# Moving the expert output-bias rows from the key buffer to the near-key buffer, and reordering the Pool engine's per-batch work

A Trainium2 kernel in raw Bass, reviewed for correctness before it was run.

## The reference

~~~python
import numpy as np
import jax
import jax.numpy as jnp
def _softmax(x, axis=-1):
    return jax.nn.softmax(x, axis=axis)
def _gelu(x):
    return jax.nn.gelu(x, approximate=True)
def _silu(x):
    return jax.nn.silu(x)
def _sigmoid(x):
    return jax.nn.sigmoid(x)
def _layernorm(x, axis=-1, eps=1e-05):
    m = jnp.mean(x, axis=axis, keepdims=True)
    v = jnp.var(x, axis=axis, keepdims=True)
    return (x - m) / jnp.sqrt(v + eps)
def _scatter_add(tgt, idx, src, axis=0):
    return tgt.at[idx].add(src)
def _segment_sum(src, seg, n):
    return jax.ops.segment_sum(src, seg, n)
kernel_name = 'mk_prb_d1_jaxref_r8_5d59aa'
def setup_inputs(seed: int=0):
    np.random.seed(seed)
    _w = jnp.asarray
    def _L0_attn_setup():
        import jax, jax.numpy as jnp
        import numpy as np
        B, L, E, H, WINDOW = (4, 128, 128, 16, 4)
        D = E // H
        SCALING = D ** (-0.5)
        def _get_relative_embeddings(emb, length):
            pad_length = max(length - (WINDOW + 1), 0)
            if pad_length > 0:
                emb = jnp.pad(emb, ((0, 0), (pad_length, pad_length), (0, 0)))
            start = max(WINDOW + 1 - length, 0)
            return emb[:, start:start + 2 * length - 1]
        def _rel_to_abs(x):
            bh, length, _ = x.shape
            x = jnp.pad(x, ((0, 0), (0, 0), (0, 1)))
            xf = x.reshape(bh, length * 2 * length)
            xf = jnp.pad(xf, ((0, 0), (0, length - 1)))
            xfin = xf.reshape(bh, length + 1, 2 * length - 1)
            return xfin[:, :length, length - 1:]
        def _abs_to_rel(x):
            bh, length, _ = x.shape
            x = jnp.pad(x, ((0, 0), (0, 0), (0, length - 1)))
            xf = x.reshape(bh, length * (2 * length - 1))
            xf = jnp.pad(xf, ((0, 0), (length, 0)))
            xfin = xf.reshape(bh, length, 2 * length)
            return xfin[:, :, 1:]
        key = jax.random.key(seed)
        ks = jax.random.split(key, 12)
        s = E ** (-0.5)
        return {'hidden_states': jax.random.normal(ks[0], (B, L, E), dtype=jnp.float32), 'Wq': jax.random.normal(ks[1], (E, E), dtype=jnp.float32) * s, 'bq': jnp.zeros((E,), dtype=jnp.float32), 'Wk': jax.random.normal(ks[2], (E, E), dtype=jnp.float32) * s, 'bk': jnp.zeros((E,), dtype=jnp.float32), 'Wv': jax.random.normal(ks[3], (E, E), dtype=jnp.float32) * s, 'bv': jnp.zeros((E,), dtype=jnp.float32), 'Wo': jax.random.normal(ks[4], (E, E), dtype=jnp.float32) * s, 'bo': jnp.zeros((E,), dtype=jnp.float32), 'emb_rel_k': jax.random.normal(ks[5], (1, 2 * WINDOW + 1, D), dtype=jnp.float32) * SCALING, 'emb_rel_v': jax.random.normal(ks[6], (1, 2 * WINDOW + 1, D), dtype=jnp.float32) * SCALING}
    _L0_attn_in = _L0_attn_setup()
    def _L0_ffn_setup():
        import jax, jax.numpy as jnp
        import numpy as np
        TOPK = 2
        CAPACITY_FACTOR = 1.0
        EPS = 1e-06
        B, S, D = (4, 512, 128)
        E = 8
        SUB_H = 256 // E
        key = jax.random.key(seed)
        ks = jax.random.split(key, 7)
        x = jax.random.normal(ks[0], (B, S, D), dtype=jnp.float32)
        w_gate_w = jax.random.normal(ks[1], (D, E), dtype=jnp.float32) * 0.02
        w_gate_b = jnp.zeros((E,), jnp.float32)
        W1 = jax.random.normal(ks[2], (E, D, SUB_H), dtype=jnp.float32) * 0.02
        b1 = jnp.zeros((E, SUB_H), jnp.float32)
        W2 = jax.random.normal(ks[3], (E, SUB_H, D), dtype=jnp.float32) * 0.02
        b2 = jnp.zeros((E, D), jnp.float32)
        return {'x': x, 'w_gate_w': w_gate_w, 'w_gate_b': w_gate_b, 'W1': W1, 'b1': b1, 'W2': W2, 'b2': b2}
    _L0_ffn_in = _L0_ffn_setup()
    _d = {'L0_attn_hidden_states': _L0_attn_in['hidden_states'], 'L0_attn_Wq': _L0_attn_in['Wq'], 'L0_attn_bq': _L0_attn_in['bq'], 'L0_attn_Wk': _L0_attn_in['Wk'], 'L0_attn_bk': _L0_attn_in['bk'], 'L0_attn_Wv': _L0_attn_in['Wv'], 'L0_attn_bv': _L0_attn_in['bv'], 'L0_attn_Wo': _L0_attn_in['Wo'], 'L0_attn_bo': _L0_attn_in['bo'], 'L0_attn_emb_rel_k': _L0_attn_in['emb_rel_k'], 'L0_attn_emb_rel_v': _L0_attn_in['emb_rel_v'], 'L0_ffn_w_gate_w': _L0_ffn_in['w_gate_w'], 'L0_ffn_w_gate_b': _L0_ffn_in['w_gate_b'], 'L0_ffn_W1': _L0_ffn_in['W1'], 'L0_ffn_b1': _L0_ffn_in['b1'], 'L0_ffn_W2': _L0_ffn_in['W2'], 'L0_ffn_b2': _L0_ffn_in['b2']}
    _x0 = _d['L0_attn_hidden_states']
    _d['L0_attn_hidden_states'] = jax.random.normal(jax.random.fold_in(jax.random.key(seed), 1), (8, 512, 128), dtype=_x0.dtype)
    del _x0
    return _d
def reference(L0_attn_hidden_states, L0_attn_Wq, L0_attn_bq, L0_attn_Wk, L0_attn_bk, L0_attn_Wv, L0_attn_bv, L0_attn_Wo, L0_attn_bo, L0_attn_emb_rel_k, L0_attn_emb_rel_v, L0_ffn_w_gate_w, L0_ffn_w_gate_b, L0_ffn_W1, L0_ffn_b1, L0_ffn_W2, L0_ffn_b2):
    def _L0_attn_ref(hidden_states, Wq, bq, Wk, bk, Wv, bv, Wo, bo, emb_rel_k, emb_rel_v):
        import jax, jax.numpy as jnp
        import numpy as np
        B, L, E, H, WINDOW = (4, 128, 128, 16, 4)
        D = E // H
        SCALING = D ** (-0.5)
        def _get_relative_embeddings(emb, length):
            pad_length = max(length - (WINDOW + 1), 0)
            if pad_length > 0:
                emb = jnp.pad(emb, ((0, 0), (pad_length, pad_length), (0, 0)))
            start = max(WINDOW + 1 - length, 0)
            return emb[:, start:start + 2 * length - 1]
        def _rel_to_abs(x):
            bh, length, _ = x.shape
            x = jnp.pad(x, ((0, 0), (0, 0), (0, 1)))
            xf = x.reshape(bh, length * 2 * length)
            xf = jnp.pad(xf, ((0, 0), (0, length - 1)))
            xfin = xf.reshape(bh, length + 1, 2 * length - 1)
            return xfin[:, :length, length - 1:]
        def _abs_to_rel(x):
            bh, length, _ = x.shape
            x = jnp.pad(x, ((0, 0), (0, 0), (0, length - 1)))
            xf = x.reshape(bh, length * (2 * length - 1))
            xf = jnp.pad(xf, ((0, 0), (length, 0)))
            xfin = xf.reshape(bh, length, 2 * length)
            return xfin[:, :, 1:]
        bsz, tgt_len, _ = hidden_states.shape
        def shape(t):
            return t.reshape(bsz, tgt_len, H, D).transpose(0, 2, 1, 3).reshape(bsz * H, tgt_len, D)
        q = shape((hidden_states @ Wq + bq) * SCALING)
        k = shape(hidden_states @ Wk + bk)
        v = shape(hidden_states @ Wv + bv)
        src_len = k.shape[1]
        attn_weights = jnp.einsum('btd,bsd->bts', q, k)
        rel_k = _get_relative_embeddings(emb_rel_k, src_len)
        rel_logits = jnp.einsum('btd,md->btm', q, rel_k[0])
        attn_weights = attn_weights + _rel_to_abs(rel_logits)
        attn_probs = jax.nn.softmax(attn_weights, axis=-1)
        attn_output = jnp.einsum('bts,bsd->btd', attn_probs, v)
        rel_v = _get_relative_embeddings(emb_rel_v, src_len)
        rel_weights = _abs_to_rel(attn_probs)
        attn_output = attn_output + jnp.einsum('btm,md->btd', rel_weights, rel_v[0])
        out = attn_output.reshape(bsz, H, tgt_len, D).transpose(0, 2, 1, 3).reshape(bsz, tgt_len, E)
        return out @ Wo + bo
    def _L0_ffn_ref(x, w_gate_w, w_gate_b, W1, b1, W2, b2):
        import jax, jax.numpy as jnp
        import numpy as np
        TOPK = 2
        CAPACITY_FACTOR = 1.0
        EPS = 1e-06
        B, S, D = (4, 512, 128)
        E = 8
        SUB_H = 256 // E
        Bx, Sx, Dx = x.shape
        Ex = w_gate_b.shape[0]
        K = Sx // 2
        capacity = int(CAPACITY_FACTOR * Bx)
        gate_scores = jax.nn.softmax(x @ w_gate_w + w_gate_b, axis=-1)
        _, top_idx = jax.lax.top_k(gate_scores, TOPK)
        mask = jax.nn.one_hot(top_idx, Ex, dtype=gate_scores.dtype).sum(axis=-2)
        masked = gate_scores * mask
        denom = masked.sum(axis=0, keepdims=True) + EPS
        route = masked / denom * capacity
        route_eb = jnp.transpose(route, (2, 0, 1))
        _, seq_ids = jax.lax.top_k(route_eb, K)
        seq_ids = jnp.sort(seq_ids, axis=-1)
        xg = jax.vmap(lambda idx: jnp.take_along_axis(x, idx[..., None], axis=1))(seq_ids)
        h = jnp.einsum('ebkd,edh->ebkh', xg, W1) + b1[:, None, None, :]
        h = jax.nn.gelu(h, approximate=False)
        o = jnp.einsum('ebkh,ehd->ebkd', h, W2) + b2[:, None, None, :]
        flat_ids = (jnp.arange(Bx)[None, :, None] * Sx + seq_ids).reshape(-1)
        outs = jnp.zeros((Bx * Sx, Dx), x.dtype).at[flat_ids].add(o.reshape(-1, Dx))
        return outs.reshape(Bx, Sx, Dx)
    x = L0_attn_hidden_states
    xn = _layernorm(x, axis=-1)
    x = x + _L0_attn_ref(xn, L0_attn_Wq, L0_attn_bq, L0_attn_Wk, L0_attn_bk, L0_attn_Wv, L0_attn_bv, L0_attn_Wo, L0_attn_bo, L0_attn_emb_rel_k, L0_attn_emb_rel_v) + _L0_ffn_ref(xn, L0_ffn_w_gate_w, L0_ffn_w_gate_b, L0_ffn_W1, L0_ffn_b1, L0_ffn_W2, L0_ffn_b2)
    return x
_drawn_inputs = setup_inputs
def setup_inputs(seed=0):
    import zlib
    import numpy as np
    out = dict(_drawn_inputs(seed))
    spreads = {'L0_attn_bq': (0.0, 0.799),
     'L0_attn_bk': (0.0, 2.0),
     'L0_attn_bv': (0.0, 0.1),
     'L0_attn_bo': (0.0, 0.1),
     'L0_ffn_w_gate_b': (0.0, 0.1),
     'L0_ffn_b1': (0.0, 0.705),
     'L0_ffn_b2': (0.0, 0.1)}
    factors = {'L0_attn_emb_rel_k': 8.0, 'L0_attn_emb_rel_v': 8.0, 'L0_ffn_W1': 3.023}
    for name, (base, spread) in spreads.items():
        noise = np.random.default_rng([zlib.crc32(name.encode()), seed]).standard_normal(out[name].shape)
        drawn = base * np.exp(spread * noise) if base else spread * noise
        out[name] = jnp.asarray(drawn.astype(out[name].dtype))
    for name, factor in factors.items():
        out[name] = (out[name] * factor).astype(out[name].dtype)
    return out
~~~

## The kernel before

This version passed the check below.

Parts that the change does not touch are left out, as marked.

~~~python
import numpy as np
import concourse.bass as bass
from concourse import mybir
from contextlib import ExitStack
fp32 = mybir.dt.float32
bf16 = mybir.dt.bfloat16
int32 = mybir.dt.int32
ALU = mybir.AluOpType
ACT = mybir.ActivationFunctionType
AX = mybir.AxisListType
B, T, E, H = 8, 512, 128, 16
D = E // H
WINDOW = 4
J = 2 * WINDOW + 1
P = 128
TB = T // P
NEXP = 8
HID = 32
TOPK = 2
KEEP = T // 2
CAPACITY = float(B)
GATE_EPS = 1e-6
LN_EPS = 1e-5
SCALING = D ** -0.5
QUADS = 4
G = H // QUADS
UNITS = G * TB
NPROJ = 3 * E + NEXP
JH = J * H
PARTS = 3
QK_ROWS = PARTS * PARTS * D
C_ROW = QK_ROWS
BAND = P + 2 * WINDOW
NEG = -1e30
VW = 32
SEARCH_BITS = 31
TWO_ONES = 0x3F803F80
LATE = 4
FIRST_COLUMNS = (("ident", P), ("wcat", NPROJ), ("bqk", 2))
REST_COLUMNS = (("band", BAND), ("edge", 2 * JH), ("headmask", H), ("ek", J), ("ev", J * D),
                ("wo", E), ("earlier", NEXP * NEXP), ("batchmask", B), ("w1", NEXP * HID), ("b1", 2), ("w2", 2 * E), ("b2", E))
def build_program(nc, x_in, first_in, rest_in, brow_in, out):
    ctx = ExitStack()
    with ctx:
        def sb(name, shape, dt=fp32):
            return ctx.enter_context(nc.sbuf_tensor(name, shape, dt))
        def sem(name):
            return ctx.enter_context(nc.semaphore(name))
        def dram(name, shape, dt=fp32):
            return nc.dram_tensor(name, shape, dt, kind="Internal").ap()
        k_rows = dram("k_rows", [B, T + 2 * WINDOW, E])
        v_rows = dram("v_rows", [B, T + 2 * WINDOW, E])
        q_parts_dram = dram("q_parts_dram", [B, PARTS, D, H, T], bf16)
        xnT_dram = dram("xnT_dram", [B, P, T])
        k_parts_dram = dram("k_parts_dram", [B, PARTS, D, H, T], bf16)
        def columns(tensor, layout):
            views, c = [], 0
# ... lines 58 to 72 left out
        b2_rest = sb("b2_rest", [P, E])
        b2_parts = sb("b2_parts", [P, PARTS, E], bf16)
        zero_rows = sb("zero_rows", [2, G * T], bf16)
        one_col = sb("one_col", [P, 1])
# ... lines 77 to 82 left out
        shift = sb("shift", [P, B * TB])
        scores = sb("scores", [P, TB, B, NEXP])
        g_exp = sb("g_exp", [P, TB, NEXP])
        g_max = sb("g_max", [P, TB])
        g_sum = sb("g_sum", [P, TB])
        g_count = sb("g_count", [P, TB, NEXP])
        pair_gt = sb("pair_gt", [P, TB, NEXP, NEXP], bf16)
        pair_eq = sb("pair_eq", [P, TB, NEXP, NEXP], bf16)
        xn = sb("xn", [P, TB, E])
        xnT = sb("xnT", [P, T])
        nat = sb("nat", [P, TB, NPROJ])
        qT = sb("qT", [P, T])
        kT = sb("kT", [P, T])
        rest1 = sb("rest1", [P, T])
        q_parts = sb("q_parts", [P, PARTS, T], bf16)
        k_parts = sb("k_parts", [P, PARTS, T], bf16)
        Q = sb("Q", [P, QUADS, G, T], bf16)
        K = sb("K", [P, QUADS, G, T], bf16)
        vaug = sb("vaug", [P, QUADS, TB, G, D + 1])
        k_near = sb("k_near", [P, TB, J * E])
        v_near = sb("v_near", [P, TB, J * E])
        qk_prod = sb("qk_prod", [P, 2, J * E])
        pv_prod = sb("pv_prod", [P, J, E])
        near_qk = sb("near_qk", [P, TB, JH])
        rel = sb("rel", [P, TB, JH])
        near = sb("near", [P, TB, J, H])
        near_p = sb("near_p", [P, TB, J, H])
        near_v = sb("near_v", [P, TB, E])
        near_den = sb("near_den", [P, TB, H])
        neg_max = sb("neg_max", [P, 2, G, TB])
        neg_near = sb("neg_near", [P, TB, H])
        neg_c = sb("neg_c", [P, G, TB])
        c_parts = sb("c_parts", [P, 2, G, TB], bf16)
        c_used = sb("c_used", [P, TB, H])
        cT = sb("cT", [2 * UNITS, P], bf16)
        PT = sb("PT", [P, TB, G, T])
        pvT = sb("pvT", [P, T])
        o_raw = sb("o_raw", [P, TB, H, D + 1])
        den = sb("den", [P, TB, H])
        rden = sb("rden", [P, TB, H])
        o_nat = sb("o_nat", [P, TB, E])
        oT = sb("oT", [P, T])
        s_bank = [ctx.enter_context(nc.psum_tensor(f"s_bank{i}", [P, T], fp32)) for i in range(2)]
        st_bank = [ctx.enter_context(nc.psum_tensor(f"st_bank{i}", [P, T], fp32)) for i in range(2)]
        pv_bank = ctx.enter_context(nc.psum_tensor("pv_bank", [P, T], fp32))
        m0 = ctx.enter_context(nc.psum_tensor("m0", [P, T], fp32))
        m1 = ctx.enter_context(nc.psum_tensor("m1", [P, T], fp32))
        m2 = ctx.enter_context(nc.psum_tensor("m2", [P, T], fp32))
        m0_b = m0[:, :].bitcast(bf16)
        PT_flat = PT[:, :, :, :].rearrange("p a g t -> p (a g t)")
        zero_pad = PT_flat[0:WINDOW, 4096:4096 + B * E].rearrange("p (b e) -> p b e", e=E)
        brow = PT_flat[0:PARTS, 6144:6144 + NPROJ + E]
        xnT_all = Q[:, :, :, :].rearrange("p q g t -> p (q g t)").bitcast(fp32).rearrange("p (b t) -> p b t", t=T)
        b2_rows = K[:, :, :, :].rearrange("p q g t -> p (q g t)")[:, 0:B * PARTS * E].rearrange("p (b i e) -> p b i e", i=PARTS, e=E)
        g_hid = PT[:, :, :, :].rearrange("p a g t -> p (a g t)")[:, 0:4 * T].rearrange("p (i c t) -> p i c t", i=2, c=2)
        ffn_out = PT[:, :, :, :].rearrange("p a g t -> p (a g t)")[:, 4 * T:6 * T].rearrange("p (i n) -> p i n", i=2)
        gtmp = k_near[:, :, :].rearrange("p a n -> p (a n)")
        expert_rows = gtmp[:, 0:B * NEXP * HID // 2].bitcast(bf16).rearrange("p (n h) -> p n h", h=HID)
        SROW = B * NEXP
        srow = gtmp[0:SROW, B * NEXP * HID // 2:]
        equal = srow[:, 0:T]
        ones_t = srow[:, T:2 * T]
        order = srow[:, 2 * T:3 * T]
        picked = srow[:, 3 * T:4 * T]
        g_den = sb("g_den", [P, TB, NEXP])
        route = sb("route", [P, TB, SROW])
        route_rows = sb("route_rows", [SROW, T])
        above = sb("above", [SROW, T], bf16)
        small = sb("small", [SROW, 8])
        cand = sb("cand", [SROW, 1], int32)
        drop = sb("drop", [SROW, 1], int32)
        sel = sb("sel", [P, T], bf16)
        sel_m1 = sb("sel_m1", [P, T], bf16)
        names = ("x0_in x_rest_in first_in rest_in brow_in pads_written zero_pad_ready rows_set scaled masks_ready block_ready setup_pool bias_ready "
                 "stats0_ready stats_ready eps0_ready eps_ready pow0_ready pow_ready "
                 "xn_ready xnT_ps xnT_ready xnT_saved xnT_back xnT_back_first pv_clear nat_ps nat_ready qkT_ps qkT_ready split_ready parts_saved kv_saved "
                 "v_near_in qk_prod_ready near_qk_ready rel_ps rel_ready near_ready gates_ready vaug_ready "
                 "st_ps exp_ready s_ps max_ready pv_ps pvT_ready o_ps o_raw_ready c_ready cT_ps cT_ready "
                 "near_c_ready near_p_ready near_v_ready near_den_ready "
                 "o_ready oT_ps oT_ready wo_ps x_res_ready dve_step pool_step "
                 "g_shift_ready g_exp_ready route_ready route_ps route_kept sel_ready expert_rows_ready b2_parts_ready b2_rows_ready h_ps g_ready y_ps ffn_ready out_even out_odd").split()
        S = {n: sem(n) for n in names}
        packed = [sem(f"packed{q}") for q in range(QUADS)]
        c_rows_in = [sem(f"c_rows_in{q}") for q in range(QUADS)]
        k_near_in = [sem(f"k_near_in{half}") for half in range(2)]
        PACK_DMAS = 2 + PARTS
        block = ctx.enter_context(nc.Block())
        def wait(eng, s, value):
            if isinstance(value, int) and value <= 0:
                return
            eng.wait_ge(s, value)
        class Steps:
            def __init__(self, eng, s):
                self.eng, self.s, self.n = eng, s, 0
            def did(self, ins):
                ins.then_inc(self.s, 1)
                self.n = self.n + 1
            def settle(self):
                self.eng.wait_ge(self.s, self.n)
        def at(b):
            return slice(b, b + 1) if isinstance(b, int) else bass.ds(b, 1)
        def span(start, size):
            return slice(start, start + size) if isinstance(start, int) else bass.ds(start, size)
        def band_columns(blk):
            lo, hi = max(0, blk * P - WINDOW), min(T, (blk + 1) * P + WINDOW)
            m = lo - (blk * P - WINDOW)
            return slice(lo, hi), slice(m, m + hi - lo)
        @block.sync
        def _(sp):
            def load(dst, src, s):
# ... lines 193 to 235 left out
            def save_parts(b):
                for n, (dst, src) in enumerate(((q_parts_dram, q_parts), (k_parts_dram, k_parts))):
                    sp_wait(S["split_ready"], line(b, 2, n + 1))
                    for i in range(PARTS):
                        d = part(dst, b, i * E * T, E * T).rearrange("(d h t) -> h d t", h=H, t=T)
                        sp.dma_start(d, src[:, i, :]).then_inc(S["parts_saved"], 16)
            def pack(b, q, free):
                sp_wait(S["st_ps"], free)
                sp.dma_start(Q[C_ROW:C_ROW + 2, q, :, :].rearrange("p g t -> p (g t)"), zero_rows[:, :]).then_inc(packed[q], 16)
                sp_wait(S["parts_saved"], line(b, 16 * 2 * PARTS, 16 * 2 * PARTS))
                size, row = G * T, H * T
                src = part(q_parts_dram, b, q * size, size)
                src = bass.AP(tensor=src.tensor, offset=src.offset, ap=[[0, PARTS], [row, PARTS * D], [1, size]])
                dst = Q[0:QK_ROWS, q, :, :].rearrange("p g t -> p (g t)")
                sp.dma_start(dst, src).then_inc(packed[q], 16)
                for i in range(PARTS):
                    src = part(k_parts_dram, b, i * E * T + q * size, size)
                    src = bass.AP(tensor=src.tensor, offset=src.offset, ap=[[0, PARTS], [row, D], [1, size]])
                    dst = K[i * PARTS * D:(i + 1) * PARTS * D, q, :, :].rearrange("p g t -> p (g t)")
                    sp.dma_start(dst, src).then_inc(packed[q], 16)
            zero = (0, 0)
# ... lines 257 to 267 left out
            load_v_near(zero)
            def body(b, first, last):
                units = QUADS * UNITS
                nxt = after(b)
                if not first:
                    load_v_near(b)
                pack(b, 3, line(b, units))
                if not last:
                    save_xnT(nxt)
                    save_kv(nxt)
                    load_k_near(nxt)
                    save_parts(nxt)
                    for q in range(QUADS - 1):
                        pack(nxt, q, line(b, units, UNITS * (q + 1)))
                if last:
                    sp_wait(S["xnT_saved"], 16 * B)
                    for q in range(QUADS):
                        sp_wait(S["st_ps"], line(b, units, UNITS * (q + 1)))
                        sp.dma_start(xnT_all[:, 2 * q:2 * q + 2, :],
                                     xnT_dram[2 * q:2 * q + 2].rearrange("b p t -> p b t"))\
# ... lines 288 to 301 left out
        def _(pe):
# ... lines 303 to 319 left out
            def relative(b, n):
# ... lines 321 to 326 left out
                ins = pe.matmul(bank[:, 0:JH], qT[:, n * P:(n + 1) * P], ek_block[:, :, :].rearrange("p j h -> p (j h)"),
                                start=True, stop=not at_edge)
                if at_edge:
                    ins = pe.matmul(bank[:, 0:JH], ident[:, :], edge[:, n // (TB - 1), :], start=False, stop=True)
                ins.then_inc(S["rel_ps"], 1)
            def s_unit(b, q, u):
                if u == 0:
                    pe.wait_ge(packed[q], 16 * PACK_DMAS * (b + 1))
                done = QUADS * UNITS * b + UNITS * q + u
                wait(pe, S["max_ready"], done - 1)
                g, n = u // TB, u % TB
# ... lines 338 to 342 left out
            def st_unit(b, q, u):
                if u == 0:
                    pe.wait_ge(c_rows_in[q], 16 * (b + 1))
                done = QUADS * UNITS * b + UNITS * q + u
                wait(pe, S["exp_ready"], done - 1)
                n, g = u // G, u % G
# ... lines 349 to 351 left out
                pe.matmul(bank[:, cols], ident_b[:, :], band_b[:, mask], start=False, stop=True,
                          skip_group_check=True).then_inc(S["st_ps"], 1)
            def pv(b, q, n):
                pe.wait_ge(S["exp_ready"], QUADS * UNITS * b + UNITS * q + G * (n + 1))
                if n == 0:
                    pe.wait_ge(S["vaug_ready"], QUADS * b + q + 1)
# ... lines 358 to 373 left out
            def transpose_c(b, q):
                pe.wait_ge(S["c_ready"], QUADS * b + q + 1)
                wait(pe, S["o_raw_ready"], QUADS * b + q - 2)
                pe.transpose(m0_b[0:2 * UNITS, 0:P], c_parts[:, :, :, :].rearrange("p i g n -> p (i g n)"),
                             ident_b[:, :]).then_inc(S["cT_ps"], 1)
            def transpose_attn(b, bank_free):
# ... lines 380 to 404 left out
            for q in range(2):
                for u in range(UNITS):
                    s_unit(0, q, u)
                    if q == 1 and u == 1:
                        transpose_c(0, 0)
            def body(b, last):
                first = isinstance(b, int) and b == 0
                for q in range(QUADS):
                    for u in range(UNITS):
                        st_unit(b, q, u)
                        if u % G == 1:
                            if u >= G:
                                pv(b, q, u // G - 1)
                            elif q > 0:
                                pv(b, q - 1, TB - 1)
                            elif not first:
                                pv(b - 1, QUADS - 1, TB - 1)
                        if q < 2:
                            s_unit(b, q + 2, u)
                        elif not last:
                            s_unit(b + 1, q - 2, u)
                        if u == 8:
                            if q > 0:
                                transpose_o(b, q - 1)
                            elif not first:
                                transpose_o(b - 1, QUADS - 1)
                        if u == 3:
                            if q < QUADS - 1:
                                transpose_c(b, q + 1)
                            elif not last:
                                transpose_c(b + 1, 0)
                        if isinstance(b, int) and b == B - 2 and (q, u) == (2, 1):
                            pe.wait_ge(S["oT_ready"], b)
                            pe.wait_ge(S["route_ready"], 1)
                            for n in range(TB):
                                ins = pe.transpose(m1[0:B * NEXP, n * P:(n + 1) * P], route[:, n, :], ident[:, :])
                            ins.then_inc(S["route_ps"], 1)
                        if q == 0 and not last:
                            if u == 6:
                                transposes_xn(b + 1)
# ... lines 445 to 448 left out
                        if q == 1:
                            if not last and u in (3, 4, 7, 8):
                                relative(b + 1, (3, 4, 7, 8).index(u))
                            if not first and u == 10:
                                transpose_attn(b - 1, (lambda: pe.wait_ge(S["route_kept"], 1)) if last else
                                               lambda: pe.wait_ge(S["rel_ready"], TB * (b + 1) + 3))
                            if not first and u == 13:
                                project_out(b - 1, (lambda: pe.wait_ge(S["x_res_ready"], b - 1)) if last else
                                            (lambda: pe.wait_ge(S["rel_ready"], TB * (b + 1) + 4)))
            body(0, False)
# ... lines 459 to 465 left out
            def ffn_hidden(i):
                for half in range(2):
                    for c in range(2):
                        bank = h_bank[2 * half + c]
                        pe.matmul(bank[:, :], w1[:, c * P:(c + 1) * P],
                                  xnT_all[:, at(2 * i + half), :].rearrange("p o t -> p (o t)"), start=True, stop=False)
                        rows = expert_rows[:, span((2 * i + half) * NEXP + 4 * c, 4), :].rearrange("p e h -> p (e h)")
                        pe.matmul(bank[:, :], rows, sel_m1[:, :], start=False, stop=True).then_inc(S["h_ps"], 1)
            def ffn_sums(i):
                for half in range(2):
                    pe.wait_ge(S["g_ready"], 4 * i + 2 * half + 2)
                    if isinstance(i, int) and half == 0:
                        pe.wait_ge(S["b2_rows_ready"], PARTS)
                    wait(pe, S["ffn_ready"], 2 * i + half - 1)
                    for n in range(TB):
                        cols = slice(n * P, (n + 1) * P)
                        for c in range(2):
                            pe.matmul(y_bank[half][:, cols], g_hid[:, half, c, cols], w2[:, c, :],
                                      start=(c == 0), stop=False)
                        for k in range(PARTS):
                            ins = pe.matmul(y_bank[half][:, cols], sel[:, cols],
                                            b2_rows[:, at(2 * i + half), k, :].rearrange("p o e -> p (o e)"),
                                            start=False, stop=(k == PARTS - 1))
                    ins.then_inc(S["y_ps"], 1)
            pe.wait_ge(S["xnT_back_first"], 16)
# ... lines 491 to 506 left out
        def _(act):
# ... lines 508 to 527 left out
            def copy_qkT(b, n):
                act.wait_ge(S["qkT_ps"], 2 * b + n + 1)
                wait(act, S["split_ready"], 2 * b - 1 + n)
                wait(act, S["parts_saved"], 16 * 2 * PARTS * b)
                act.activation((q_parts, k_parts)[n][:, 0, :], (m1, m2)[n][:, :], ACT.Identity, bias=bqk[:, n:n + 1])
            def keep_qkT(b, n):
# ... lines 534 to 540 left out
            def exp_unit(b, q, u):
                done = QUADS * UNITS * b + UNITS * q + u
                act.wait_ge(S["st_ps"], done + 1)
                n, g = u // G, u % G
                if g == 0:
# ... lines 546 to 551 left out
            def copy_c(b, q):
                act.wait_ge(S["cT_ps"], QUADS * b + q + 1)
                if q > 0:
                    act.wait_ge(c_rows_in[q - 1], 16 * (b + 1))
                elif not (isinstance(b, int) and b == 0):
                    act.wait_ge(c_rows_in[QUADS - 1], 16 * b)
                act.activation(cT[:, :], m0_b[0:2 * UNITS, 0:P], ACT.Copy).then_inc(S["cT_ready"], 1)
                act.wait_ge(S["cT_ready"], QUADS * b + q + 1)
                act.dma_start(Q[C_ROW:C_ROW + 2, q, :, :], cT[:, :]).then_inc(c_rows_in[q], 16)
# ... lines 561 to 588 left out
            act.wait_ge(S["stats_ready"], 1)
            def body(b, last):
                first = isinstance(b, int) and b == 0
                for q in range(QUADS):
                    for u in range(UNITS):
                        exp_unit(b, q, u)
                        if u == 3:
                            if q > 0:
                                copy_pv(b, q - 1)
                            elif not first:
                                copy_pv(b - 1, QUADS - 1)
                        if u == 4:
                            if q < QUADS - 1:
                                copy_c(b, q + 1)
                            elif not last:
                                copy_c(b + 1, 0)
                        if q == 0 and not last:
                            if u < TB:
                                normalize(b + 1, (u,))
# ... lines 608 to 615 left out
                        if q == 1:
                            if not last and u in (3, 4, 7, 8):
                                copy_rel(b + 1, (3, 4, 7, 8).index(u))
                            if not first and u == 10:
                                copy_oT(b - 1)
                        if q == 2 and u == 6:
                            near_exp(b)
                        if q == 1 and u == 1 and not last:
                            gates_exp(b + 1)
            body(0, False)
# ... lines 626 to 643 left out
        def _(pool):
# ... lines 645 to 653 left out
            def near_products(b, n):
# ... lines 655 to 662 left out
                pool.tensor_tensor(halves[:, :, 0, :], halves[:, :, 0, :], halves[:, :, 1, :], ALU.add)\
                    .then_inc(S["qk_prod_ready"], 1)
            def fill_vaug(b, q):
                pool.wait_ge(S["nat_ready"], TB * (b + 1))
                wait(pool, S["pv_ps"], QUADS * TB * (b - 1) + TB * (q + 1))
# ... lines 668 to 672 left out
                ins.then_inc(S["vaug_ready"], 1)
            def near_values(b, n):
                pool.wait_ge(S["near_p_ready"], b + 1)
                own.settle()
# ... lines 677 to 690 left out
                for n in range(TB):
                    v4 = v_near[:, n, :].rearrange("p (j h d) -> p j h d", j=J, h=H)
                    e4 = ev[:, :].rearrange("p (j o d) -> p j o d", j=J, o=1).to_broadcast([P, J, H, D])
                    own.did(pool.tensor_tensor(v4, v4, e4, ALU.add))
            pool.memset(minus_half[:, :], -0.5).then_inc(S["setup_pool"], 1)
            pool.memset(zero_pad, 0.0).then_inc(S["zero_pad_ready"], 1)
            pool.wait_ge(S["setup_pool"], 1)
            pool.wait_ge(S["eps0_ready"], 1)
            pool.tensor_tensor(rstd[:, 0:TB], var_eps[:, 0:TB], minus_half[:, 0:TB], ALU.pow).then_inc(S["pow0_ready"], 1)
            pool.memset(zero_rows[:, :], 0.0).then_inc(S["rows_set"], 1)
            pool.memset(Q[:, :, :, :].rearrange("p q g t -> p (q g t)").bitcast(int32), 0).then_inc(S["rows_set"], 1)
            pool.memset(K[:, :, :, :].rearrange("p q g t -> p (q g t)").bitcast(int32), TWO_ONES).then_inc(S["rows_set"], 1)
            own.did(pool.memset(one_col[:, :], 1.0))
            own.did(pool.memset(vaug[:, :, :, :, :].rearrange("p q n g c -> p (q n g c)"), 0.0))
            own.settle()
            own.did(pool.memset(vaug[:, :, :, :, D:D + 1].rearrange("p q n g o -> p (q n g) o"), 1.0))
            own.settle()
            def inverse_deviations(first_batch, end, count):
                pool.wait_ge(S["eps_ready"], count)
                c = slice(first_batch * TB, end * TB)
                pool.tensor_tensor(rstd[:, c], var_eps[:, c], minus_half[:, c], ALU.pow).then_inc(S["pow_ready"], 1)
            inverse_deviations(1, LATE, 1)
            for n in range(TB):
                near_products(0, n)
            for q in range(QUADS):
                fill_vaug(0, q)
            def body(b, last):
                first = isinstance(b, int) and b == 0
                if not first:
                    fill_vaug(b, QUADS - 1)
                add_emb_v(b)
                if not last:
                    for n in range(2):
                        split(b + 1, n)
                    for n in range(TB):
                        near_products(b + 1, n)
                    if first:
                        inverse_deviations(LATE, B, 2)
                    for q in range(2):
                        fill_vaug(b + 1, q)
                if last:
                    own.settle()
                    rep = ident[:, 0:B * NEXP].rearrange("p (n o) -> p n o", o=1).to_broadcast([P, B * NEXP, HID])
                    pool.tensor_scalar(expert_rows, rep, -NEG, 0.0, ALU.mult, ALU.add).then_inc(S["expert_rows_ready"], 1)
                    pool.memset(ones_t, 1.0).then_inc(S["expert_rows_ready"], 1)
                for n in range(TB):
                    near_values(b, n)
                if last:
                    pool.wait_ge(S["st_ps"], QUADS * UNITS * b + 2 * UNITS)
                    pool.wait_ge(S["b2_parts_ready"], 1)
                    for i in range(PARTS):
                        part = b2_parts[:, i, :].rearrange("p (o e) -> p o e", o=1).to_broadcast([P, B, E])
                        mask = batchmask[:, :].rearrange("p (b o) -> p b o", o=1).to_broadcast([P, B, E])
                        pool.tensor_tensor(b2_rows[:, :, i, :], part, mask, ALU.mult).then_inc(S["b2_rows_ready"], 1)
                if not last:
                    fill_vaug(b + 1, 2)
            body(0, False)
            steps = TB + 2 * 2 + TB * (4 + 1)
            start = own.n
            with pool.Fori(1, B - 1) as b:
                own.n = (b - 1) * steps + start
                body(b, False)
            own.n = start + (B - 2) * steps
            body(B - 1, True)
        @block.vector
        def _(dve):
            own = Steps(dve, S["dve_step"])
            def three_parts(dst, src, rest, ready=None):
                own.did(dve.tensor_copy(dst(0), src))
                own.settle()
                own.did(dve.tensor_tensor(rest, src, dst(0), ALU.subtract))
                own.settle()
                own.did(dve.tensor_copy(dst(1), rest))
                own.settle()
                ins = dve.tensor_tensor(dst(2), rest, dst(1), ALU.subtract)
                if ready is not None:
                    ins.then_inc(ready, 1)
                else:
                    own.did(ins)
                    own.settle()
            def sum_near_qk(b, n):
                dve.wait_ge(S["qk_prod_ready"], TB * b + n + 1)
                if n == 0:
                    wait(dve, S["near_ready"], b)
                dve.tensor_reduce(near_qk[:, n, :], qk_prod[:, n % 2, :].rearrange("p (m d) -> p m d", d=D)[:, :, 0:D // 2],
                                  AX.X, ALU.add)\
                    .then_inc(S["near_qk_ready"], 1)
            def near_logits(b):
                own.settle()
                dve.wait_ge(S["near_qk_ready"], TB * (b + 1))
                dve.wait_ge(S["rel_ready"], TB * (b + 1))
                wait(dve, S["near_c_ready"], b)
                dve.tensor_tensor(near[:, :, :, :].rearrange("p n j h -> p n (j h)"), near_qk[:, :, :], rel[:, :, :], ALU.add)\
                    .then_inc(S["near_ready"], 1)
            def near_maxima(b):
                dve.wait_ge(S["near_ready"], b + 1)
                own.did(dve.tensor_reduce(neg_near[:, :, :], near[:, :, :, :].rearrange("p n j h -> p n h j"), AX.X, ALU.max,
                                          negate=True))
            def max_unit(b, q, u):
                dve.wait_ge(S["s_ps"], QUADS * UNITS * b + UNITS * q + u + 1)
                dve.tensor_reduce(neg_max[:, q % 2, u // TB, u % TB:u % TB + 1], s_bank[u % 2][:, :], AX.X, ALU.max, negate=True)\
                    .then_inc(S["max_ready"], 1)
            def row_maximum(b, q, step):
                hs = slice(q * G, q * G + G)
                own.settle()
                if step == 0:
                    dve.wait_ge(S["max_ready"], QUADS * UNITS * b + UNITS * (q + 1))
                    own.did(dve.tensor_tensor(neg_c[:, :, :], neg_max[:, q % 2, :, :], neg_near[:, :, hs].rearrange("p n g -> p g n"),
                                              ALU.min))
# ... lines 800 to 818 left out
            def gates_shift(b):
# ... lines 820 to 822 left out
                own.settle()
                gm = g_max[:, :].rearrange("p (n o) -> p n o", o=1).to_broadcast([P, TB, NEXP])
                dve.tensor_tensor(g_exp[:, :, :], gl, gm, ALU.subtract).then_inc(S["g_shift_ready"], 1)
            def gate_pairs(b):
                other = nat[:, :, 3 * E:NPROJ].rearrange("p n (o f) -> p n o f", o=1).to_broadcast([P, TB, NEXP, NEXP])
                mine = nat[:, :, 3 * E:NPROJ].rearrange("p n (e o) -> p n e o", o=1).to_broadcast([P, TB, NEXP, NEXP])
                return other, mine
            def gates_equal(b):
# ... lines 831 to 833 left out
            def gates_earlier(b):
                own.settle()
                tri = earlier[:, :].rearrange("p (o m) -> p o m", o=1).to_broadcast([P, TB, NEXP * NEXP])
                flat_eq = pair_eq[:, :, :, :].rearrange("p n e f -> p n (e f)")
                own.did(dve.tensor_tensor(flat_eq, flat_eq, tri, ALU.mult))
# ... lines 839 to 850 left out
            def gates_score(b):
                own.settle()
                gr = g_sum[:, :].rearrange("p (n o) -> p n o", o=1).to_broadcast([P, TB, NEXP])
                own.did(dve.tensor_tensor(g_exp[:, :, :], g_exp[:, :, :], gr, ALU.mult))
                own.settle()
# ... lines 856 to 917 left out
            own.settle()
            br = gtmp[0:PARTS, 1024:1024 + NPROJ + E]
            bparts = qk_prod[0:PARTS, :, :].rearrange("p a n -> p (a n)")[:, 0:3 * (NPROJ + E) // 2 + 2].bitcast(bf16)
            NB = NPROJ + E
            three_parts(lambda i: bparts[:, i * NB:(i + 1) * NB], brow, br)
            own.did(dve.tensor_scalar(brow_parts[0:PARTS, :], bparts[:, 0:NB], ident[0:PARTS, 0:1], None, ALU.mult))
            for i in (1, 2):
                own.settle()
                ins = dve.scalar_tensor_tensor(brow_parts[0:PARTS, :], bparts[:, i * NB:(i + 1) * NB], ident[0:PARTS, i:i + 1],
                                               brow_parts[0:PARTS, :], ALU.mult, ALU.add)
                if i == 1:
                    own.did(ins)
# ... lines 930 to 953 left out
            dve.memset(pv_bank[:, :], 0.0).then_inc(S["pv_clear"], 1)
            for u in range(UNITS):
                max_unit(0, 0, u)
                if u % 4 == 3:
# ... lines 958 to 962 left out
            gate_steps = (gates_shift, gates_equal, gates_above, gates_earlier, gates_before, gates_count, gates_sum, gates_score)
            for u in range(UNITS):
                max_unit(0, 1, u)
                if u < len(gate_steps):
                    gate_steps[u](0)
            def during_first_batch(q, u):
                blocks = (B - LATE) * TB
                if q * UNITS + u < blocks:
                    block_stats(LATE * TB + q * UNITS + u)
                if (q, u) == (1, 1):
                    gather_stats(LATE, B)
# ... lines 974 to 982 left out
            def selection():
# ... lines 984 to 995 left out
                own.settle()
                gd = g_den[:, :, :].rearrange("p n (o e) -> p n o e", o=1).to_broadcast([P, TB, B, NEXP])
                dve.tensor_tensor(route[:, :, :].rearrange("p n (b e) -> p n b e", e=NEXP), scores[:, :, :, :], gd, ALU.mult).then_inc(S["route_ready"], 1)
                yield
                dve.wait_ge(S["route_ps"], 1)
# ... lines 1001 to 1029 left out
            FINISH_AT = ((0, 10), (0, 11), (1, 3))
            NEAR_QK_AT = ((1, 10), (1, 12), (2, 6), (2, 8))
            GATE_STEPS_AT = ((0, 13), (0, 14), (0, 15), (1, 4), (1, 5), (1, 6), (1, 7), (1, 8))
            def body(b, last, select=None):
                first = isinstance(b, int) and b == 0
                for q in range(QUADS):
                    due = (b, q + 1) if q < QUADS - 1 else (b + 1, 0)
                    if q < QUADS - 1 or not last:
                        row_maximum(*due, 0)
                    for u in range(UNITS):
                        if q < 2:
                            max_unit(b, q + 2, u)
                        elif not last:
                            max_unit(b + 1, q - 2, u)
                        if u < 3 and (q < QUADS - 1 or not last):
# ... lines 1045 to 1102 left out
def kernel(**inputs):
# ... lines 1104 to 1108 left out
    arrays = {
        "x": a["hidden_states"],
        "brow": np.tile(np.concatenate([a["bq"], a["bk"], a["bv"], a["w_gate_b"], a["bo"]])[None], (PARTS, 1)),
    }
    blocks = {
# ... lines 1114 to 1116 left out
        "ek": np.tile(a["emb_rel_k"][0].T, (H, 1)),
        "ev": np.tile(a["emb_rel_v"].reshape(1, J * D), (P, 1)),
# ... lines 1119 to 1121 left out
        "b2": np.tile(a["b2"], (P // NEXP, 1)),
# ... lines 1123 to 1130 left out
    blocks |= {
# ... lines 1132 to 1135 left out
        "earlier": np.tile((np.arange(NEXP)[None, :] < np.arange(NEXP)[:, None]).astype(f).reshape(1, -1), (P, 1)),
# ... lines 1137 to 1143 left out
    args = [nc.dram_tensor(n, v.shape, mybir.dt.from_np(v.dtype), kind="ExternalInput").ap() for n, v in arrays.items()]
    out = nc.dram_tensor("out_0", (B, T, E), fp32, kind="ExternalOutput").ap()
# ... lines 1146 to 1149 left out
~~~

## The change

The FFN tail needs `b2_rows`, a bf16 table of three-part expert biases masked by batch. It used to be overlaid on `K`, so Pool had to wait until the last batch's score matmuls had released half of `K`. The table now takes the unused tail of `k_near` behind the selection scratch, a buffer that is already free when the last batch starts. Pool can therefore build it beside `expert_rows`, without the `st_ps` wait, and run `near_values` afterwards as the closing step of its body.

~~~diff
--- before.py
+++ after.py
@@ -132,9 +132,8 @@
         PT_flat = PT[:, :, :, :].rearrange("p a g t -> p (a g t)")
         zero_pad = PT_flat[0:WINDOW, 4096:4096 + B * E].rearrange("p (b e) -> p b e", e=E)
         brow = PT_flat[0:PARTS, 6144:6144 + NPROJ + E]
         xnT_all = Q[:, :, :, :].rearrange("p q g t -> p (q g t)").bitcast(fp32).rearrange("p (b t) -> p b t", t=T)
-        b2_rows = K[:, :, :, :].rearrange("p q g t -> p (q g t)")[:, 0:B * PARTS * E].rearrange("p (b i e) -> p b i e", i=PARTS, e=E)
         g_hid = PT[:, :, :, :].rearrange("p a g t -> p (a g t)")[:, 0:4 * T].rearrange("p (i c t) -> p i c t", i=2, c=2)
         ffn_out = PT[:, :, :, :].rearrange("p a g t -> p (a g t)")[:, 4 * T:6 * T].rearrange("p (i n) -> p i n", i=2)
         gtmp = k_near[:, :, :].rearrange("p a n -> p (a n)")
         expert_rows = gtmp[:, 0:B * NEXP * HID // 2].bitcast(bf16).rearrange("p (n h) -> p n h", h=HID)
@@ -143,8 +142,10 @@
         equal = srow[:, 0:T]
         ones_t = srow[:, T:2 * T]
         order = srow[:, 2 * T:3 * T]
         picked = srow[:, 3 * T:4 * T]
+        b2_rows = gtmp[:, B * NEXP * HID // 2 + 4 * T:][:, 0:B * PARTS * E // 2].bitcast(bf16).rearrange(
+            "p (b i e) -> p b i e", i=PARTS, e=E)
         g_den = sb("g_den", [P, TB, NEXP])
         route = sb("route", [P, TB, SROW])
         route_rows = sb("route_rows", [SROW, T])
         above = sb("above", [SROW, T], bf16)
@@ -732,19 +733,15 @@
                     own.settle()
                     rep = ident[:, 0:B * NEXP].rearrange("p (n o) -> p n o", o=1).to_broadcast([P, B * NEXP, HID])
                     pool.tensor_scalar(expert_rows, rep, -NEG, 0.0, ALU.mult, ALU.add).then_inc(S["expert_rows_ready"], 1)
                     pool.memset(ones_t, 1.0).then_inc(S["expert_rows_ready"], 1)
-                for n in range(TB):
-                    near_values(b, n)
-                if last:
-                    pool.wait_ge(S["st_ps"], QUADS * UNITS * b + 2 * UNITS)
                     pool.wait_ge(S["b2_parts_ready"], 1)
                     for i in range(PARTS):
                         part = b2_parts[:, i, :].rearrange("p (o e) -> p o e", o=1).to_broadcast([P, B, E])
                         mask = batchmask[:, :].rearrange("p (b o) -> p b o", o=1).to_broadcast([P, B, E])
                         pool.tensor_tensor(b2_rows[:, :, i, :], part, mask, ALU.mult).then_inc(S["b2_rows_ready"], 1)
-                if not last:
-                    fill_vaug(b + 1, 2)
+                for n in range(TB):
+                    near_values(b, n)
             body(0, False)
             steps = TB + 2 * 2 + TB * (4 + 1)
             start = own.n
             with pool.Fori(1, B - 1) as b:
~~~

## The check

The check is the build for the chip, then a run in the instruction-level simulator with its race detector on. The run must end, and the outputs must be finite and agree with the reference within bounds. The ways it can end:

A. it passes
B. a data race: two accesses to the same memory (SBUF, PSUM or DRAM) that nothing orders, a PSUM bank conflict among them
C. a semaphore race: a wait that different increments can meet, or an increment or clear that is not ordered with a wait and can change what the wait sees
D. deadlock or hang: instructions wait on each other for ever, whether the build finds the cycle, the simulator stops, or the run times out
E. NaN or inf turns up in an output or on the way
F. wrong values: finite, but they differ from the reference by more than the check allows
G. a read of memory that was never written or still holds another tile's data, or an access out of bounds
H. the build refuses the kernel: no space, an operand or instruction that the hardware rules do not allow, or a check of the builder such as low-precision accumulation
I. the chip stops the program with an error

## The review, before the run

**`vaug` and `vaug_ready`: the place that deserves the least trust.** The reorder also deletes `if not last: fill_vaug(b + 1, 2)`. No other line takes over that fill. The body keeps `for q in range(2): fill_vaug(b + 1, q)` and, when not first, `fill_vaug(b, QUADS - 1)`. For every batch from 1 on, quad 2 is never filled, and its increment of `vaug_ready` is lost.

Increments over the run:
- prologue: 4
- `body(0)`: 2
- each of the six loop trips b = 1..6: 1 + 2 = 3, so 18
- `body(7)`: 1
- total: 25

The PE waits in `pv` with `pe.wait_ge(S["vaug_ready"], QUADS * b + q + 1)`, up to 32. Wait 26, at b=6, q=1, can never be met. A hang is certain from visible lines alone.

It should come earlier:
- After `body(0)` the count is 6. `fill_vaug(1, 3)` makes it 7.
- `pv(1,2)` needs 7 and passes on quad 3's increment, reading batch 0's values in quad 2.
- `pv(1,3)` needs 8, which is now `fill_vaug(2, 0)`. That fill first waits for `nat_ready` of batch 2.
- If the unseen copy into the single `nat` buffer waits for all four fills of batch 1 (`vaug_ready` ≥ 8), the cycle closes in batch 1. Some such guard is likely, since `fill_vaug(1, 3)` reads `nat`.

Without that guard, borrowed counts carry the PE to batch 3:
- `fill_vaug(3, 3)` gives 13, which serves `pv(3,0)`.
- `pv(3,1,0)`, at q=1, u=5, needs 14, which is `fill_vaug(4, 0)`.
- That fill follows all of `near_products(4, n)`. `qk_prod` has two slots, so n=2 must wait for `sum_near_qk`, whose first place in `NEAR_QK_AT` is (1, 10).
- At that place DVE has already passed `max_unit(3, 3, 10)`, whose `s_unit` the PE issues at u=10, behind its block at u=5. This is a cycle.

**Would a race be reported first?** On the path up to the stall, every quad that was filled is read after its fill. The borrowed increment always comes later in Pool's program order. Each refill still waits on `pv_ps` for its own quad. The stale quad 2 is a value error with no unordered access, and the run never reaches the output comparison. All `vaug_ready` increments come from Pool, so no competing increments meet the waits.

**New home of `b2_rows`.** `gtmp` has 4·9·128 = 4608 fp32 columns. `expert_rows` takes 0..1024, the four `srow` tiles 1024..3072, and `b2_rows` 3072..4608 (8·3·128/2 = 1536). The fit is exact, with no overlap. The bitcast gives 3072 bf16 elements, which matches `(b i e)`.

**Reuse of `k_near`.** The last batch's `near_products` run in the previous Pool body. The last body does `own.settle()` before it overwrites the buffer, as `expert_rows` already relied on. No later key load targets the buffer. Safe.

**Dropped `st_ps` wait.** It protected `K`, which is no longer written here. Safe.

**`b2_rows_ready`.** Three increments against `pe.wait_ge(S["b2_rows_ready"], PARTS)`. Safe.

**`b2_parts_ready` before `near_values`.** If DVE made `b2_parts` only after something that needs the last `near_values`, this order would also stall. The producer is not shown. It is a smaller doubt.

**`own.n` accounting.** `steps = TB + 2 * 2 + TB * (4 + 1)` leaves no term for `fill_vaug`, whose visible increment goes to `vaug_ready`. The loop's step arithmetic stays right.

**Numerics, shapes, space.** The arithmetic and operand dtypes are unchanged and nothing new is allocated.

Chances: A 2%, B 2%, C 1%, D 91%, E 0.5%, F 2%, G 1%, H 0.3%, I 0.2%.

Forecast: D.

## The result

The version deadlocked.

~~~text
DeadlockException: Deadlock detected!
simulate(): machine quiescent with 12 timeline(s) still parked — deadlock:
  core 0 I-1208: parked on DeviceAcquire { device: Engine { engine: PE, component: WAIT_STAGE }, role: OTHER, parts: DeviceParts { mask: 65535, mode: 0 } }
  core 0 I-1208: parked on SemWait { wait: SyncWait { sync_type: semaphore, id: 127, ant_name: Some("nat_ready"), wait_mode: sem_ge_reg, wait_value: None, wait_reg: Some("PE_tmp_1205") }, receive_overhead_ns: 29 }
  core 0 I-1209: parked on DeviceAcquire { device: Engine { engine: PE, component: WAIT_STAGE }, role: OTHER, parts: DeviceParts { mask: 65535, mode: 0 } }
  core 0 I-1211: parked on DeviceAcquire { device: Engine { engine: PE, component: WAIT_STAGE }, role: OTHER, parts: DeviceParts { mask: 65535, mode: 0 } }
  core 0 I-3482: parked on SemWait { wait: SyncWait { sync_type: semaphore, id: 140, ant_name: Some("vaug_ready"), wait_mode: sem_ge_reg, wait_value: None, wait_reg: Some("Activation_tmp_3355") }, receive_overhead_ns: 4 }
  core 0 I-4240: parked on SemWait { wait: SyncWait { sync_type: semaphore, id: 129, ant_name: Some("qkT_ready"), wait_mode: sem_ge_reg, wait_value: None, wait_reg: Some("Pool_tmp_4237") }, receive_overhead_ns: 8 }
  core 0 I-5094: parked on SemWait { wait: SyncWait { sync_type: semaphore, id: 143, ant_name: Some("s_ps"), wait_mode: sem_ge_reg, wait_value: None, wait_reg: Some("DVE_tmp_5091") }, receive_overhead_ns: 7 }
  core 0 I-5096: parked on DeviceAcquire { device: Engine { engine: DVE, component: WAIT_STAGE }, role: OTHER, parts: DeviceParts { mask: 65535, mode: 0 } }
  core 0 I-6113: parked on SemWait { wait: SyncWait { sync_type: semaphore, id: 127, ant_name: Some("nat_ready"), wait_mode: sem_ge_reg, wait_value: None, wait_reg: Some("SP_tmp_196") }, receive_overhead_ns: 0 }
  Core 0: PL waits for ACT, ACT waits for PL.
  The program has branches, so an instruction said to be still to come may never run.
  Core 0: PL is stuck at I-4240 (EventSemaphore, just before kernel.py:651): qkT_ready (Sem129) is 4 and must be >= 5. ACT I-3525 (Activation, kernel.py:535) would add 1, but comes 21 instructions after I-3482, where ACT is stuck; 1 more instruction would add to it.
  Core 0: ACT is stuck at I-3482 (EventSemaphore, just before kernel.py:528): vaug_ready (Sem140) is 7 and must be >= 8. PL I-4226 (TensorTensor, kernel.py:672) adds 1 on each pass of its loop, and PL is stuck in that loop at I-4240; 3 more instructions would add to it.
[cut]
~~~

## The repair

A later version passed the same check. Against the failing version:

~~~diff
--- before.py
+++ after.py
@@ -735,18 +735,20 @@
                     pool.tensor_scalar(expert_rows, rep, -NEG, 0.0, ALU.mult, ALU.add).then_inc(S["expert_rows_ready"], 1)
                     pool.memset(ones_t, 1.0).then_inc(S["expert_rows_ready"], 1)
                     pool.wait_ge(S["b2_parts_ready"], 1)
                     for i in range(PARTS):
                         part = b2_parts[:, i, :].rearrange("p (o e) -> p o e", o=1).to_broadcast([P, B, E])
                         mask = batchmask[:, :].rearrange("p (b o) -> p b o", o=1).to_broadcast([P, B, E])
                         pool.tensor_tensor(b2_rows[:, :, i, :], part, mask, ALU.mult).then_inc(S["b2_rows_ready"], 1)
                 for n in range(TB):
                     near_values(b, n)
+                if not last:
+                    fill_vaug(b + 1, 2)
             body(0, False)
             steps = TB + 2 * 2 + TB * (4 + 1)
             start = own.n
             with pool.Fori(1, B - 1) as b:
                 own.n = (b - 1) * steps + start
                 body(b, False)
             own.n = start + (B - 2) * steps
             body(B - 1, True)
         @block.vector
~~~

## Why

**The fault.** The edit moved the `b2_rows` block ahead of `near_values` and deleted the `if last:` that opened it. The same edit removed the two lines that followed the block: `if not last:` and `fill_vaug(b + 1, 2)`. No other line fills quad 2 for batches after batch 0. Each fill ends in `ins.then_inc(S["vaug_ready"], 1)`, so each body but the last gives one increment too few.

**The count.** The prologue fills all four quads of batch 0, which gives 4. `body(0)` fills quads 0 and 1 of batch 1, which gives 6. The first loop trip, b = 1, opens with `fill_vaug(b, QUADS - 1)`, which gives 7. The tool reports the same number: `vaug_ready (Sem140) is 7 and must be >= 8`. In the version before, `body(0)` made three fills, so the count stood at 8 at this point.

**The cycle, in code order.**

- On ACT, the waiter is I-3482, which wants 8. That is the four fills of each of batches 0 and 1. I-3525, which adds to `qkT_ready`, comes 21 instructions later on the same engine.
- On Pool, in trip b = 1, the code runs `fill_vaug(1, 3)`, then `add_emb_v(1)`, then `split(2, n)`, then `near_products(2, n)`, and only then `fill_vaug(2, 0)`. That last call would be the eighth increment.
- Pool is parked at I-4240 because `qkT_ready` is 4 and must be at least 5. Two increments per batch make 4 for batches 0 and 1, so 5 is the first of batch 2. That fits `split(2, 0)`.

ACT therefore waits for an increment that lies behind Pool's wait, and Pool waits for one that lies behind ACT's. The tool says so: `PL waits for ACT, ACT waits for PL.`

PE and SP are parked on `nat_ready` and DVE on `s_ps`. The printed part of the message names only Pool and ACT as the cycle. The other three are most likely starved by it, but the lines behind the PE and SP waits are left out.

**The repair.** It restores `if not last:` and `fill_vaug(b + 1, 2)` at the end of the Pool body. The count is then 7 after `body(0)` and 8 after the opening fill of trip 1, so the increment ACT waits for now comes ahead of `split` in Pool's order. The run total returns to 4 + 3 + 6·4 + 1 = 32, the highest value `pv` asks for.

This is a cure and not a silencing. Quad 2 is again written for every batch, so `pv` no longer takes another quad's increment as its own.

The repair leaves the rest of the edit in place: the new home of `b2_rows`, the dropped `st_ps` wait, and `b2_parts_ready` ahead of `near_values`. That version passed, so none of these caused the failure.

**Not settled.** The text of ACT's wait and of `split` is left out, so what ACT protects is inferred from the threshold of 8. A copy into the single `nat` buffer is the likely reason.

## On a chip

Yes: the two engines wait on semaphore values that only the other's later instructions can produce, so the kernel would hang on a chip as well. This rests on the instruction order in the code and the tool's message, and the Trainium skill's page "Debugging Trainium Hangs" lists unsatisfiable semaphore waits among the causes of kernel hangs. It was not run on a chip.

## The review in hindsight

The forecast was right, and so was the cause. The deciding step was to treat the deleted `fill_vaug(b + 1, 2)` as a lost semaphore increment and to count it: 25 increments against waits up to 32, with 7 standing after `fill_vaug(1, 3)`. The review also named a conditional that the tool's message fits, a guard of `vaug_ready` ≥ 8 that closes the cycle in batch 1; that this guard stands on the `nat` copy remains inferred.

One link differs in detail. The review put Pool's block at `fill_vaug(2, 0)`, waiting for `nat_ready`. The tool shows Pool stopped earlier, on `qkT_ready`, which fits `split(2, 0)`. The printed body already places `split(b + 1, n)` ahead of that fill, so asking what `split` must wait for, though its text is left out, could have pointed to the nearer link. Pool stands on one side of the cycle in both accounts (the review did not name the engine of the copy), and the conclusion does not change.

The longer trace to batch 3 held only if the guard were absent, and the run did not get that far. The smaller doubt about `b2_parts_ready` is closed by the repaired version, which keeps that order and passes.

## What to carry to other kernels

When a block is moved, compare every deleted line with the added lines, and recount each semaphore that a deleted call increments against the largest value waited for. Here the move itself passed the check once the lost call was back; the neighbouring call lost with it is what stopped the kernel. With cumulative thresholds, one lost increment lets a later fill stand in for the missing one, so the stall can appear on an engine and a semaphore far from the edit.
